# A change to a kernel

A Trainium2 kernel in Tile for eight cores. Each change is traced through the code before it is run; then its result is given, and at the end why.

## The inputs

From the reference program:

~~~python
kernel_name = 'mk_xattn_ffn_d1_seqx_r4_336b1c'
~~~

The reference program's inputs, by name, type and shape, before any split over the cores:

~~~text
x: bfloat16 [8, 256, 256]
ctx_1024: bfloat16 [8, 256, 256]
L0_xattn_W_q: bfloat16 [256, 256]
L0_xattn_W_k: bfloat16 [256, 256]
L0_xattn_W_v: bfloat16 [256, 256]
L0_xattn_b_v: bfloat16 [256]
L0_xattn_W_o: bfloat16 [256, 256]
L0_xattn_b_o: bfloat16 [256]
L0_ffn_wg: bfloat16 [256, 8]
L0_ffn_w1: bfloat16 [8, 256, 1024]
L0_ffn_b1: bfloat16 [8, 1024]
L0_ffn_w2: bfloat16 [8, 1024, 256]
L0_ffn_b2: bfloat16 [8, 256]
~~~

## The kernel

This version passes the check below.

~~~python
import contextlib
import numpy as np
import ml_dtypes
import concourse.bass as bass
from concourse import mybir
from concourse.libnrt import PhysicalAddress, get_dma_mask_from_physical, logical_to_physical_core_id
BF = mybir.dt.bfloat16
F32 = mybir.dt.float32
I32 = mybir.dt.int32
U32 = mybir.dt.uint32
ET = mybir.EngineType
ALU = mybir.AluOpType
ACT = mybir.ActivationFunctionType
AX = mybir.AxisListType
R8 = ("core_a", "core_b", "hbm")
NEG = -1.0e30
C_ID, C_ON, C_KR, A_END = 0, 128, 256, 258
C_N0, C_N1, C_T0, C_T1, M_END = 0, 128, 256, 384, 512
C_US, C_IO, C_E8, C_END = 0, 128, 640, 648
def input_shard_spec():
    return {"x": (R8, None, None), "ctx_1024": (R8, None, None)}
def _tables():
    p = np.arange(128)[:, None]
    f = np.arange(128)[None, :]
    a = np.zeros((128, A_END), np.float32)
    a[:, C_ID:C_ID + 128] = p == f
    a[:, C_KR] = -(p[:, 0] % 32 == 16).astype(np.float32)
    a[:, C_ON:C_ON + 128] = 1.0
    m = np.zeros((128, M_END), np.float32)
    c = np.zeros((128, C_END), np.float32)
    strict = np.where(f < p, 0.0, NEG)
    first = strict.copy()
    first[0, 0] = 0.0
    m[:, C_N0:C_N0 + 128] = first
    m[:, C_N1:C_N1 + 128] = strict
    m[:, C_T0:C_T0 + 128] = first.T
    m[:, C_T1:C_T1 + 128] = strict.T
    c[:, C_US:C_US + 128] = p < f
    c[:, C_IO:C_IO + 512] = np.arange(512)[None, :] - 256.0
    c[:, C_E8:C_E8 + 8] = np.arange(8)[None, :]
    rank = np.zeros((8, 128, 8), np.float32)
    for r in range(8):
        rank[r, :, :r] = 1.0
    bf = ml_dtypes.bfloat16
    return a.astype(bf), m.astype(bf), c.astype(bf), rank
def kernel(tc, ins, outs):
    nc = tc.nc
    out = outs[0]
    V, S, G, T = nc.vector, nc.scalar, nc.gpsimd, nc.tensor
    atab, mtab, ctab, rtab = _tables()
    atab = nc.inline_tensor(atab, "atab")
    mtab = nc.inline_tensor(mtab, "mtab")
    ctab = nc.inline_tensor(ctab, "ctab")
    rtab = nc.inline_tensor(rtab, "rtab")
    with contextlib.ExitStack() as es:
        cp = es.enter_context(tc.tile_pool(name="consts", bufs=1))
        wp = es.enter_context(tc.tile_pool(name="weights", bufs=1))
        ap = es.enter_context(tc.tile_pool(name="acts", bufs=1))
        tp = es.enter_context(tc.tile_pool(name="tmp", bufs=2))
        ps = es.enter_context(tc.tile_pool(name="ps", bufs=1, space=bass.MemoryType.PSUM))
        def big(name, shape=(128, 512), dt=F32):
            return ps.tile(list(shape), dt, tag="w", bufs=4, name=name)
        def ex(name, shape=(128, 512), dt=F32):
            return ps.tile(list(shape), dt, tag="e", bufs=2, name=name)
        def one(name, shape=(128, 512), dt=F32):
            return ps.tile(list(shape), dt, tag="q", bufs=2, name=name)
        S.preload_act_table_set("natural_log_exp_and_others")
        x_sb = ap.tile([128, 2, 256], BF, name="x_sb")
        c_sb = ap.tile([128, 2, 256], BF, name="c_sb")
        cta = cp.tile([128, A_END], BF, name="cta")
        mt = cp.tile([128, M_END], BF, name="mt")
        ct = cp.tile([128, C_END], BF, name="ct")
        wraw = {n: wp.tile([128, 2, 256], BF, name="w" + n) for n in "qkvo"}
        ld = lambda n: ins["L0_xattn_W_" + n][:, :].rearrange("(k p) f -> p k f", p=128)
        rt = cp.tile([128, 8], F32, name="rt")
        bob = cp.tile([128, 256], BF, name="bob")
        bvb = cp.tile([128, 256], BF, name="bvb")
        wg = wp.tile([128, 2, 8], BF, name="wg")
        b1p = cp.tile([128, 128], BF, name="b1p")
        boT = cp.tile([128, 2], BF, name="boT")
        b2sb = cp.tile([128, 256], BF, name="b2sb")
        G.memset(b2sb[:], 0.0)
        nc.sync.dma_start(out=x_sb[:], in_=ins["x"][0].rearrange("(a p) d -> p a d", p=128))
        nc.scalar.dma_start(out=c_sb[:], in_=ins["ctx_1024"][0].rearrange("(a p) d -> p a d", p=128))
        nc.sync.dma_start(out=cta[:], in_=atab[:, :])
        nc.sync.dma_start(out=wraw["q"][:], in_=ld("q"))
        nc.sync.dma_start(out=wraw["k"][:], in_=ld("k"))
        nc.sync.dma_start(out=mt[:], in_=mtab[:, :])
        nc.sync.dma_start(out=wg[:], in_=ins["L0_ffn_wg"][:, :].rearrange("(k p) e -> p k e", p=128))
        nc.sync.dma_start(out=wraw["v"][:], in_=ld("v"))
        nc.sync.dma_start(out=wraw["o"][:], in_=ld("o"))
        nc.sync.dma_start(out=bvb[:], in_=ins["L0_xattn_b_v"][:].unsqueeze(0).to_broadcast([128, 256]))
        nc.sync.dma_start(out=bob[:], in_=ins["L0_xattn_b_o"][:].unsqueeze(0).to_broadcast([128, 256]))
        nc.sync.dma_start(out=boT[:], in_=ins["L0_xattn_b_o"][:].rearrange("(k p) -> p k", p=128))
        nc.sync.dma_start(out=ct[:], in_=ctab[:, :])
        nc.sync.dma_start(out=b2sb[0:8, :], in_=ins["L0_ffn_b2"][:, :])
        nc.sync.dma_start(out=b1p[0:64, :], in_=ins["L0_ffn_b1"][:, :].rearrange("e (t p) -> (e t) p", p=128))
        w1, w2 = [], []
        for e in range(8):
            a = wp.tile([128, 2, 1024], BF, name=f"w1_{e}")
            b = wp.tile([128, 8, 256], BF, name=f"w2_{e}")
            w1.append(a)
            w2.append(b)
        def load_expert(e):
            nc.sync.dma_start(out=w1[e][:], in_=ins["L0_ffn_w1"][e].rearrange("(k p) h -> p k h", p=128))
            nc.sync.dma_start(out=w2[e][:], in_=ins["L0_ffn_w2"][e].rearrange("(k p) h -> p k h", p=128))
        for e in range(7):
            load_expert(e)
        ident = cta[:, C_ID:C_ID + 128]
        ones = cta[:, C_ON:C_ON + 128]
        ustrict = ct[:, C_US:C_US + 128]
        zz = cp.tile([128, 512], BF, name="zz")
        wqp = wp.tile([128, 2, 16, 32], BF, name="wqp")
        wkp = wp.tile([128, 2, 16, 32], BF, name="wkp")
        krow = cp.tile([128, 1], F32, name="krow")
        eps = cp.tile([128, 1], F32, name="eps")
        mpad = ap.tile([128, 2, 16, 32], BF, name="mpad")
        va = ap.tile([128, 2, 16, 17], BF, name="va")
        xn = ap.tile([128, 2, 256], BF, name="xn")
        cT = ap.tile([128, 2, 256], BF, name="cT")
        xT = ap.tile([128, 2, 256], BF, name="xT")
        kb = ap.tile([128, 4, 256], BF, name="kb")
        qb = ap.tile([128, 4, 256], BF, name="qb")
        qb2 = ap.tile([128, 4, 256], BF, name="qb2")
        pT = ap.tile([128, 3, 16, 128], BF, name="pT")
        mtmp = ap.tile([128, 2, 2, 2, 4], F32, name="mtmp")
        crow = cp.tile([1, 16], F32, name="crow")
        vtmp = ap.tile([128, 2, 256], F32, name="vtmp")
        xrT = ap.tile([128, 2, 256], BF, name="xrT")
        woT = wp.tile([128, 2, 256], BF, name="woT")
        wgo = wp.tile([128, 2, 2, 8], BF, name="wgo")
        wgc = wp.tile([128, 2, 8], F32, name="wgc")
        wgh = wp.tile([128, 2, 2, 8], BF, name="wgh")
        acc = ap.tile([128, 2, 256], F32, name="acc")
        x2 = ap.tile([128, 2, 256], BF, name="x2")
        at = ap.tile([128, 2, 256], BF, name="at")
        aT = ap.tile([128, 2, 256], BF, name="aT")
        rden = ap.tile([128, 2, 16], F32, name="rden")
        mx = ap.tile([128, 2, 8], F32, name="mx")
        b1T = cp.tile([128, 64], F32, name="b1T")
        idx = ap.tile([128, 2, 8], U32, name="idx")
        rs2 = ap.tile([128, 2], F32, name="rs2")
        nmr = ap.tile([128, 2], F32, name="nmr")
        nm = ap.tile([128, 2], F32, name="nm")
        V.memset(zz[:], 0.0)
        V.memset(wqp[:], 0.0)
        V.memset(eps[:], 1e-5)
        G.memset(wkp[:], 0.0)
        G.memset(mpad[:], 0.0)
        G.memset(va[:, :, :, 16:17], 1.0)
        G.memset(b1p[64:128, :], 0.0)
        G.memset(crow[:, 0:8], 1.0)
        G.memset(crow[:, 8:16], 0.0)
        pid = G.partition_id()
        G.dma_start(out=rt[:], in_=rtab[bass.ds(pid, 1), :, :].rearrange("o p r -> (o p) r"))
        vcopy = lambda o, i: V.tensor_copy(out=o, in_=i)
        scopy = lambda o, i: S.copy(out=o, in_=i)
        def mask4(c):
            return mt[:, c:c + 128].unsqueeze(1).to_broadcast([128, 4, 128])
        def transp_t(w, src, t):
            for k in range(2):
                T.transpose(w[:, k, :], src[:, t, k * 128:(k + 1) * 128], ident)
        sched = tc.manual_schedule(engines={ET.PE, ET.DVE, ET.Activation, ET.Pool})
        sched.__enter__()
        warm = big("warm")
        creg = {}
        for eng, et in ((T, ET.PE), (S, ET.Activation), (V, ET.DVE)):
            for v in (1, 2, 256):
                r = nc.alloc_register(et, f"c{v}_{et.name}")
                eng.reg_mov(r, v)
                creg[et, v] = r
        def dummy(n, cols=512):
            for i in range(n):
                T.matmul(warm[:, 0:cols], lhsT=zz[:, 0:128], rhs=zz[:, 0:cols], start=True, stop=True)
        dummy(5)
        mv1 = tp.tile([128, 2, 2], F32, name="mv1")
        st1 = [tp.tile([128, 6], F32, name=f"st1{t}", tag="st") for t in range(2)]
        for t in range(2):
            V.bn_stats(out=st1[t][:], in_=x_sb[:, t, :])
        for t in range(2):
            V.bn_aggr(out=mv1[:, t, :], in_=st1[t][:])
        rs1 = tp.tile([128, 2], F32, name="rs1")
        S.activation(out=rs1[:], in_=mv1[:, :, 1], func=ACT.Ln, bias=eps[:])
        S.activation(out=rs1[:], in_=rs1[:], func=ACT.Exp, scale=-0.5)
        cps_ = [ex(f"tpc{t}", (128, 2, 128), BF) for t in range(2)]
        for t in range(2):
            transp_t(cps_[t], c_sb, t)
        def xr_setup():
            xrp = big("xrp", (128, 2, 256), BF)
            for t in range(2):
                for k in range(2):
                    T.transpose(xrp[:, k, t * 128:(t + 1) * 128], x_sb[:, t, k * 128:(k + 1) * 128], ident)
            return xrp
        xrp = xr_setup()
        vcopy(cT[:, :, 0:128], cps_[0][:])
        scopy(cT[:, :, 128:256], cps_[1][:])
        S.activation(out=wqp[:, :, :, 0:16], in_=wraw["q"][:].rearrange("p k (h c) -> p k h c", c=16), func=ACT.Copy, scale=0.25)
        V.tensor_copy(out=krow[:], in_=cta[:, C_KR:C_KR + 1])
        V.tensor_copy(out=wkp[:, :, :, 0:16], in_=wraw["k"][:].rearrange("p k (h c) -> p k h c", c=16))
        for t in range(2):
            V.tensor_scalar(out=xn[:, t, :], in0=x_sb[:, t, :], scalar1=mv1[:, t, 0:1], scalar2=rs1[:, t:t + 1], op0=ALU.subtract, op1=ALU.mult)
        kps = [big(f"kps{i}") for i in range(2)]
        for q in range(1):
            for k in range(2):
                T.matmul(kps[q // 2][:, (q % 2) * 256:(q % 2 + 1) * 256], lhsT=wkp[:, k, 4 * q:4 * q + 4, :].rearrange("p h c -> p (h c)"), rhs=cT[:, k, :], start=(k == 0), stop=(k == 1))
        xps_ = [ex(f"tpx{t}", (128, 2, 128), BF) for t in range(2)]
        for t in range(2):
            transp_t(xps_[t], xn, t)
            (scopy if t else vcopy)(xT[:, :, t * 128:(t + 1) * 128], xps_[t][:])
        qps = [one(f"qps{i}", (128, 2, 256)) for i in range(2)]
        for q in range(1, 4):
            for k in range(2):
                T.matmul(kps[q // 2][:, (q % 2) * 256:(q % 2 + 1) * 256], lhsT=wkp[:, k, 4 * q:4 * q + 4, :].rearrange("p h c -> p (h c)"), rhs=cT[:, k, :], start=(k == 0), stop=(k == 1))
        for q in range(4):
            for k in range(2):
                T.matmul(qps[q // 2][:, q % 2, :], lhsT=wqp[:, k, 4 * q:4 * q + 4, :].rearrange("p h c -> p (h c)"), rhs=xT[:, k, :], start=(k == 0 and q % 2 == 0), stop=(k == 1), skip_group_check=True)
        S.activation(out=kb[:, 0:2, :].rearrange("p q t -> p (q t)"), in_=kps[0][:], func=ACT.Identity, bias=krow[:])
        V.tensor_scalar(out=kb[:, 2:4, :].rearrange("p q t -> p (q t)"), in0=kps[1][:], scalar1=krow[:], scalar2=None, op0=ALU.add)
        scopy(xrT[:], xrp[:])
        V.tensor_copy(out=qb[:, 0:2, :], in_=qps[0][:])
        S.copy(out=qb[:, 2:4, :], in_=qps[1][:])
        def vproj():
            vps = ex("vps", (128, 2, 256))
            for t in range(2):
                for k in range(2):
                    T.matmul(vps[:, t], lhsT=cT[:, k, t * 128:(t + 1) * 128], rhs=wraw["v"][:, k, :], start=(k == 0), stop=(k == 1))
            scopy(vtmp[:], vps[:])
            G.tensor_tensor(out=va[:, :, :, 0:16], in0=vtmp[:].rearrange("p t (h c) -> p t h c", c=16), in1=bvb[:].rearrange("p (h c) -> p h c", c=16).unsqueeze(1).to_broadcast([128, 2, 16, 16]), op=ALU.add)
        def pair(tiles, lhs, rhs, jp, mask):
            for q in range(4):
                for j2 in range(2):
                    P = slice(64 * jp + 32 * j2, 64 * jp + 32 * j2 + 32)
                    T.matmul(tiles[j2][:, q * 128:(q + 1) * 128], lhsT=lhs(P, q), rhs=rhs(P, q), start=(q == 0 or mask is None), stop=(mask is None), skip_group_check=True)
            if mask is not None:
                for j2 in range(2):
                    T.matmul(tiles[j2][:], lhsT=ident, rhs=mask4(mask), start=False, stop=True, skip_group_check=True)
            return [w[:].rearrange("p (q i) -> p q i", q=4) for w in tiles]
        def sunit(nm, t, jt, jp, mask):
            return pair([big(f"{nm}{jp}{j2}") for j2 in range(2)], lambda P, q: qb[P, q, t * 128:(t + 1) * 128], lambda P, q: kb[P, q, jt * 128:(jt + 1) * 128], jp, mask)
        def tunit(blk, kt, t, jp, mask, al):
            us = pair([al(f"t{blk}{jp}{j2}") for j2 in range(2)], lambda P, q: kb[P, q, kt * 128:(kt + 1) * 128], lambda P, q: qb2[P, q, t * 128:(t + 1) * 128], jp, mask)
            for j2 in range(2):
                S.activation(out=pT[:, blk].rearrange("p (q j) i -> p j q i", j=4)[:, 2 * jp + j2], in_=us[j2], func=ACT.Exp)
        mx4 = mpad[:].rearrange("p t (q j) c -> p t j q c", j=4)
        def addmax(t, jp, eng):
            P = slice(64 * jp, 64 * jp + 64)
            for q in range(4):
                T.matmul(qps[q // 2][P, q % 2, t * 128:(t + 1) * 128], lhsT=mpad[:, t, 4 * q + 2 * jp:4 * q + 2 * jp + 2, :].rearrange("p h c -> p (h c)"), rhs=ident, start=False, stop=True, skip_group_check=True)
            for i in range(2):
                eng(qb2[P, 2 * i:2 * i + 2, t * 128:(t + 1) * 128], qps[i][P, :, t * 128:(t + 1) * 128])
        def rmax(dst, u):
            V.tensor_reduce(out=dst, in_=u, axis=AX.X, op=ALU.max)
        def s0(jp):
            return sunit("s0_", 0, 0, jp, C_N0)
        def s1(jt, jp):
            return sunit(f"s1{jt}_", 1, jt, jp, C_N1 if jt else None)
        def max0(jp, us):
            for j2 in range(2):
                rmax(mx4[:, 0, 2 * jp + j2, :, 16], us[j2])
        def max1(jt, jp, us):
            for j2 in range(2):
                rmax(mtmp[:, jp, jt, j2], us[j2])
        def both1(jp):
            V.tensor_tensor(out=mx4[:, 1, 2 * jp:2 * jp + 2, :, 16], in0=mtmp[:, jp, 0], in1=mtmp[:, jp, 1], op=ALU.max)
        def t0(jp, al):
            tunit(0, 0, 0, jp, C_T0, al)
        def t1(jp, al):
            tunit(1, 0, 1, jp, None, al)
        def t2(jp, al):
            tunit(2, 1, 1, jp, C_T1, al)
        def small_setup():
            wsum = big("wsum", (128, 8))
            for k in range(2):
                T.matmul(wsum[:], lhsT=ones, rhs=wg[:, k, :], start=(k == 0), stop=(k == 1))
            V.scalar_tensor_tensor(out=wgc[:], in0=wsum[:].unsqueeze(1).to_broadcast([128, 2, 8]), scalar=-1.0 / 256, in1=wg[:], op0=ALU.mult, op1=ALU.add)
            V.tensor_copy(out=wgh[:, 0], in_=wgc[:])
            V.tensor_tensor(out=wgh[:, 1], in0=wgc[:], in1=wgh[:, 0], op=ALU.subtract)
        def wo_setup():
            wop = ex("wop", (128, 2, 256), BF)
            for t in range(2):
                for k in range(2):
                    T.transpose(wop[:, k, t * 128:(t + 1) * 128], wraw["o"][:, t, k * 128:(k + 1) * 128], ident)
            scopy(woT[:], wop[:])
        gTe = ap.tile([128, 2, 128], BF, name="gTe")
        every = [ap.tile([128, 8, 256], BF, name=f"every{t}") for t in range(2)]
        vproj()
        wo_setup()
        small_setup()
        u = s0(0)
        max0(0, u)
        G.memset(gTe[:], 0.0)
        for t in range(2):
            G.memset(every[t][:], 0.0)
        u = s0(1)
        max0(1, u)
        u = s1(0, 0)
        max1(0, 0, u)
        addmax(0, 0, scopy)
        u = s1(1, 0)
        max1(1, 0, u)
        both1(0)
        addmax(0, 1, scopy)
        u = s1(0, 1)
        max1(0, 1, u)
        t0(0, ex)
        addmax(1, 0, scopy)
        u = s1(1, 1)
        max1(1, 1, u)
        both1(1)
        t1(0, big)
        t0(1, ex)
        addmax(1, 1, vcopy)
        t2(0, big)
        avp = {0: one("avp0")}
        lps = [avp[0][:, 304:312]]
        wgb = big("wgp")
        wgp = wgb[:, 0:16].rearrange("p (k e) -> p k e", k=2)
        for k in range(2):
            for i in range(4):
                kd, hl = i % 2, i // 2
                T.matmul(wgp[:, k], lhsT=woT[:, kd, k * 128:(k + 1) * 128], rhs=wgh[:, hl, kd, :], start=(i == 0 and k == 0), stop=(i == 3), skip_group_check=True)
        T.matmul(wgb[:, 16:80], lhsT=b1p[:], rhs=ident[:, 0:64], start=False, stop=True, skip_group_check=True)
        V.tensor_copy(out=wgo[:, 0], in_=wgp)
        V.tensor_tensor(out=wgo[:, 1], in0=wgp, in1=wgo[:, 0], op=ALU.subtract)
        V.tensor_copy(out=b1T[:], in_=wgb[:, 16:80])
        t1(1, ex)
        t2(1, big)
        avp[1] = one("avp1")
        lps.append(avp[1][:, 304:312])
        def lps0(t):
            for i in range(4):
                kd, hl = i % 2, i // 2
                T.matmul(lps[t], lhsT=xrT[:, kd, t * 128:(t + 1) * 128], rhs=wgh[:, hl, kd, :], start=(i == 0), stop=False, skip_group_check=True)
                T.matmul(lps[t], lhsT=boT[:, kd:kd + 1].to_broadcast([128, 128]), rhs=wgh[:, hl, kd, :], start=False, stop=False, skip_group_check=True)
        for i in range(2):
            T.matmul(avp[0][:], lhsT=zz[:, 0:128], rhs=zz[:], start=True, stop=True, skip_group_check=True)
        lps0(0)
        lps0(1)
        def dummy3(n):
            for i in range(n):
                T.matmul(dm[:], lhsT=zz[:, 0:128], rhs=zz[:], start=True, stop=True, skip_group_check=True)
        def av(t, js):
            a = avp[t]
            for j in js:
                for q in range(4):
                    h = 4 * q + j
                    o = a[:, h * 17:h * 17 + 17]
                    if t == 0:
                        T.matmul(o, lhsT=pT[:, 0, h, :], rhs=va[:, 0, h, :], start=False, stop=True, skip_group_check=True)
                    else:
                        T.matmul(o, lhsT=pT[:, 1, h, :], rhs=va[:, 0, h, :], start=False, stop=False, skip_group_check=True)
                        T.matmul(o, lhsT=pT[:, 2, h, :], rhs=va[:, 1, h, :], start=False, stop=True, skip_group_check=True)
        def norm(t):
            av4 = avp[t][:, 0:272].rearrange("p (h c) -> p h c", c=17)
            V.reciprocal(out=rden[:, t, :], in_=av4[:, :, 16])
            V.tensor_tensor(out=at[:, t].rearrange("p (h c) -> p h c", c=16), in0=av4[:, :, 0:16], in1=rden[:, t, :].unsqueeze(2).to_broadcast([128, 16, 16]), op=ALU.mult)
        def attT(t, eng):
            w = ex(f"tpa{t}", (128, 2, 128), BF)
            transp_t(w, at, t)
            eng(aT[:, :, t * 128:(t + 1) * 128], w[:])
        ow = {}
        def oproj0(t):
            w = ow[t] = big(f"ow{t}", (128, 2, 256))
            T.matmul(w[:, 0], lhsT=ident, rhs=x_sb[:, t], start=True, stop=False)
            T.matmul(w[:, 0], lhsT=ident, rhs=bob[:], start=False, stop=False)
        def oproj(t):
            for k in range(2):
                T.matmul(ow[t][:, 0], lhsT=aT[:, k, t * 128:(t + 1) * 128], rhs=wraw["o"][:, k, :], start=False, stop=(k == 1))
        def logits(t):
            for i in range(4):
                k, hl = i % 2, i // 2
                T.matmul(lps[t], lhsT=aT[:, k, t * 128:(t + 1) * 128], rhs=wgo[:, hl, k, :], start=False, stop=(i == 3), skip_group_check=True)
            V.max(out=mx[:, t, :], in_=lps[t])
            V.max_index(out=idx[:, t, :], in_max=mx[:, t, :], in_values=lps[t])
        mv2 = tp.tile([128, 2, 2], F32, name="mv2")
        def stats(t):
            st = tp.tile([128, 6], F32, name=f"st2{t}", tag="st")
            V.bn_stats(out=st[:], in_=ow[t][:, 0])
            V.bn_aggr(out=mv2[:, t, :], in_=st[:])
            if t == 0:
                G.tensor_scalar(out=nm[:, t:t + 1], in0=mv2[:, t, 0:1], scalar1=-1.0, scalar2=None, op0=ALU.mult)
            S.activation(out=rs2[:, t:t + 1], in_=mv2[:, t, 1:2], func=ACT.Ln, bias=eps[:])
            S.activation(out=rs2[:, t:t + 1], in_=rs2[:, t:t + 1], func=ACT.Exp, scale=-0.5)
        def norm2(t):
            S.activation(out=nmr[:, t:t + 1], in_=nm[:, t:t + 1], func=ACT.Copy, scale=rs2[:, t:t + 1])
            S.activation(out=x2[:, t], in_=ow[t][:, 0], func=ACT.Identity, scale=rs2[:, t:t + 1], bias=nmr[:, t:t + 1])
        call = ap.tile([128, 8, 16], F32, name="call")
        cstack = contextlib.ExitStack()
        cc = cstack.enter_context(tc.collective(replica_groups=[list(range(8))], shared_outs=[call[:]], sems=1))
        av(0, range(4))
        norm(0)
        av(1, (0, 1))
        dm = ex("dm")
        av(1, (2, 3))
        norm(1)
        dummy3(2)
        attT(0, scopy)
        oproj0(0)
        attT(1, scopy)
        logits(0)
        oproj(0)
        oproj0(1)
        stats(0)
        logits(1)
        oproj(1)
        def bank(name, tag, bufs, shape=(128, 2, 256), dt=F32):
            return ps.tile(list(shape), dt, tag={"h": "w", "d": "e", "y": "q"}[tag], bufs=bufs, name=name)
        e8 = ct[:, C_E8:C_E8 + 8].unsqueeze(1).unsqueeze(1).to_broadcast([128, 2, 2, 8])
        msk = ap.tile([128, 2, 2, 8], BF, name="msk")
        m12 = ap.tile([128, 2, 8], BF, name="m12")
        cum = ap.tile([128, 2, 2, 8], BF, name="cum")
        i4 = idx[:, :, 0:2].rearrange("p t k -> p k t").unsqueeze(3).to_broadcast([128, 2, 2, 8])
        stats(1)
        norm2(0)
        V.tensor_tensor(out=msk[:], in0=e8, in1=i4, op=ALU.is_equal)
        V.tensor_tensor(out=cum[:], in0=e8, in1=i4, op=ALU.is_gt)
        V.tensor_tensor(out=m12[:], in0=msk[:, 0], in1=msk[:, 1], op=ALU.add)
        yy = [bank(f"y{i}", "y", 2) for i in range(2)]
        for y in yy:
            T.matmul(y[:].rearrange("p a b -> p (a b)"), lhsT=zz[:, 0:128], rhs=zz[:], start=True, stop=True)
        ra = ex("ra")
        cb = ex("cb")
        lq = ra[:, 16:48].rearrange("p (k t e) -> p k t e", k=2, t=2)
        for k in range(2):
            for t in range(2):
                T.matmul(cb[:, 0:8], lhsT=ones, rhs=msk[:, k, t, :], start=(k == 0 and t == 0), stop=(k == 1 and t == 1), skip_group_check=True)
        for t in range(2):
            T.matmul(cb[:, 16:32], lhsT=ones, rhs=msk[:, :, t, :], start=(t == 0), stop=(t == 1), skip_group_check=True)
        for k in range(2):
            for t in range(2):
                T.matmul(cb[:, 8:16], lhsT=ones, rhs=cum[:, k, t, :], start=(k == 0 and t == 0), stop=(k == 1 and t == 1), skip_group_check=True)
        for k in range(2):
            T.matmul(ra[:, 8:16], lhsT=ones, rhs=msk[:, k, 0, :], start=(k == 0), stop=False, skip_group_check=True)
        for t in range(2):
            for k in range(2):
                T.matmul(ra[:, t * 8:t * 8 + 8], lhsT=ustrict, rhs=msk[:, k, t, :], start=False, stop=(k == 1), skip_group_check=True)
        T.matmul(ra[:, 16:48], lhsT=ustrict, rhs=msk[:].rearrange("p k t e -> p (k t e)"), start=True, stop=False, skip_group_check=True)
        T.matmul(lq[:, :, 1, :], lhsT=ones, rhs=msk[:, :, 0, :], start=False, stop=True, skip_group_check=True)
        for i in range(3):
            T.matmul(yy[1][:].rearrange("p a b -> p (a b)"), lhsT=zz[:, 0:128], rhs=zz[:], start=True, stop=True)
        lsel = ap.tile([128, 2, 8], F32, name="lsel")
        pe_ = [[ap.tile([128, 256], BF, name=f"pe{t}_{e}") for e in range(8)] for t in range(2)]
        def onehot(e):
            for t in range(2):
                o, i = pe_[t][e][:], ct[:, C_IO:C_IO + 256]
                if e >= 2:
                    o, i = (z.shape_from_register(V.shape_register(e)) for z in (o, i))
                V.tensor_scalar(out=o, in0=i, scalar1=lsel[:, t, e:e + 1], scalar2=None, op0=ALU.is_equal)
        ni = ap.tile([1, 16], I32, name="ni")
        V.tensor_tensor(out=ni[:], in0=cb[0:1, 0:16], in1=crow[:], op=ALU.max)
        V.scalar_tensor_tensor(out=lsel[:], in0=m12[:], scalar=-256.0, in1=ra[:, 0:16].rearrange("p (t e) -> p t e", t=2), op0=ALU.mult, op1=ALU.add)
        V.tensor_scalar(out=x2[:, 1], in0=ow[1][:, 0], scalar1=mv2[:, 1, 0:1], scalar2=rs2[:, 1:2], op0=ALU.subtract, op1=ALU.mult)
        onehot(0)
        offc = ap.tile([128, 24], F32, name="offc")
        V.tensor_copy(out=offc[:], in_=cb[:, 8:32])
        lp = ap.tile([128, 2, 2, 8], F32, name="lp")
        V.tensor_copy(out=lp[:], in_=lq)
        onehot(1)
        why = "counts and prefix sums of the 512 local assignments"
        offv = None
        for eng, et in ((T, ET.PE), (S, ET.Activation), (V, ET.DVE)):
            _, nv = nc.values_load_multi_w_load_instructions(ni[0:1, 0:8], [et], min_val=1, max_val=256, skip_runtime_bounds_check_because=why)
            o1, o2, o256 = (creg[et, v] for v in (1, 2, 256))
            if et == ET.PE:
                pnv = nv
            for g in range(2):
                if et != ET.PE:
                    eng.move_shape([eng.shape_register(8 + 4 * g + i) for i in range(4)], [[(o1, nv[4 * g + i]), (o256, o2), (o1, o1), (o1, o1)] for i in range(4)])
            if True:
                for g in range(2):
                    eng.move_shape([eng.shape_register(4 * g + i) for i in range(4)], [[(o1, nv[4 * g + i]), (o1, o1), (o1, o1), (o1, o1)] for i in range(4)])
            if et == ET.Activation:
                _, offv = nc.values_load_multi_w_load_instructions(ni[0:1, 8:16], [et], min_val=0, max_val=512, skip_runtime_bounds_check_because=why)
        _, offw = nc.values_load_multi_w_load_instructions(ni[0:1, 15:16], [ET.DVE], min_val=0, max_val=512, skip_runtime_bounds_check_because=why)
        onehot(2)
        cnt = ap.tile([128, 16], F32, name="cnt")
        G.tensor_copy(out=cnt[:], in_=offc[:, 8:24])
        df = ap.tile([128, 2], F32, name="df")
        rr = ap.tile([128, 2, 2], F32, name="rr")
        g1 = ap.tile([128, 2, 2], F32, name="g1")
        prod = ap.tile([128, 2, 2, 2, 8], F32, name="prod")
        ro = ap.tile([128, 2, 8], F32, name="ro")
        slot = ap.tile([128, 2, 2, 2], F32, name="slot")
        cw = ap.tile([128, 8, 16], F32, name="cw")
        gk = ap.tile([128, 2, 2], F32, name="gk")
        gm = ap.tile([128, 2, 2, 512], BF, name="gm")
        gte = ap.tile([128, 2, 8], BF, name="gte")
        def addtree(z, n):
            while n > 1:
                n //= 2
                G.tensor_tensor(out=z(0, n), in0=z(0, n), in1=z(n, 2 * n), op=ALU.add)
        (recv,) = cc.sems
        inc = cc.remote_dma_broadcast_einops(call[:], cnt[:], remote_sem=recv, repeat="R p f -> S p R f")
        G.memset(w1[7][0:1, 0, 0:1], 0.0)
        load_expert(7)
        G.tensor_tensor(out=df[:], in0=mx[:, :, 1], in1=mx[:, :, 0], op=ALU.subtract)
        G.tensor_tensor(out=df[:], in0=df[:], in1=rs2[:], op=ALU.mult)
        G.tensor_tensor(out=ro[:], in0=lsel[:], in1=offc[:, 0:8].unsqueeze(1).to_broadcast([128, 2, 8]), op=ALU.add)
        G.tensor_tensor(out=prod[:, 0], in0=msk[:], in1=ro[:].unsqueeze(1).to_broadcast([128, 2, 2, 8]), op=ALU.mult)
        addtree(lambda a, b: prod[:, 0, :, :, a:b], 8)
        for t in range(2):
            G.tensor_scalar(out=pe_[t][7][:], in0=ct[:, C_IO:C_IO + 256], scalar1=lsel[:, t, 7:8], scalar2=None, op0=ALU.is_equal)
        cc.wait_inc(recv, inc, acquire=[call[:]])
        cstack.close()
        G.tensor_tensor(out=cw[:], in0=call[:], in1=rt[:].unsqueeze(2).to_broadcast([128, 8, 16]), op=ALU.mult)
        G.tensor_tensor(out=cw[:, :, 8:16], in0=cw[:, :, 8:16], in1=call[:, :, 0:8], op=ALU.add)
        addtree(lambda a, b: cw[:, a:b], 8)
        G.tensor_tensor(out=prod[:, 1], in0=lp[:], in1=cw[:, 0].rearrange("p (k e) -> p k e", k=2).unsqueeze(2).to_broadcast([128, 2, 2, 8]), op=ALU.add)
        G.tensor_tensor(out=prod[:, 1], in0=prod[:, 1], in1=msk[:], op=ALU.mult)
        addtree(lambda a, b: prod[:, 1, :, :, a:b], 8)
        G.tensor_scalar(out=gk[:], in0=prod[:, 1, :, :, 0], scalar1=512.0, scalar2=None, op0=ALU.is_lt)
        def gates():
            S.activation(out=rr[:, 1, :], in_=df[:], func=ACT.Exp)
            V.tensor_scalar(out=rr[:, 0, :], in0=rr[:, 1, :], scalar1=1.0, scalar2=None, op0=ALU.add)
            V.reciprocal(out=g1[:, 0, :], in_=rr[:, 0, :])
            V.tensor_tensor(out=g1[:, 1, :], in0=g1[:, 0, :], in1=rr[:, 1, :], op=ALU.mult)
            G.tensor_tensor(out=gk[:], in0=gk[:], in1=g1[:], op=ALU.mult)
            G.tensor_tensor(out=prod[:, 1], in0=msk[:], in1=gk[:].unsqueeze(3).to_broadcast([128, 2, 2, 8]), op=ALU.mult)
            G.tensor_tensor(out=gte[:], in0=prod[:, 1, 0], in1=prod[:, 1, 1], op=ALU.add)
        def gmat(t, k):
            V.tensor_scalar(out=gm[:, t, k, :], in0=ct[:, C_IO:C_IO + 512], scalar1=prod[:, 0, k, t, 0:1], scalar2=gk[:, k, t:t + 1], op0=ALU.is_equal, op1=ALU.mult)
            if k:
                V.tensor_tensor(out=gm[:, t, 0], in0=gm[:, t, 0], in1=gm[:, t, 1], op=ALU.add)
        xd = [ap.tile([128, 2, 256], BF, name=f"xd{e}") for e in range(8)]
        yT = [ap.tile([128, 768], BF, name=f"yT{m}") for m in range(2)]
        hT = [[ap.tile([128, 2, 256], BF, name=f"hT{i}_{hp}") for hp in range(4)] for i in range(2)]
        r1 = lambda eng, a, e: a.shape_from_register(eng.shape_register(e))
        r2 = lambda eng, a, e: a.shape_from_register(eng.shape_register(8 + e))
        def dispatch(e):
            d = bank(f"d{e}", "d", 2)
            for m in range(2):
                for t in range(2):
                    T.matmul(r1(T, d[:, m], e), lhsT=x2[:, t, m * 128:(m + 1) * 128], rhs=r1(T, pe_[t][e][:], e), start=(t == 0), stop=(t == 1), skip_group_check=True)
            if e in (0, 3, 5):
                S.activation(out=r2(S, xd[e][:], e), in_=r2(S, d[:], e), func=ACT.Copy)
            else:
                V.tensor_copy(out=r2(V, xd[e][:], e), in_=r2(V, d[:], e))
        def layer1(e):
            for hp in range(4):
                h = bank(f"h{e}_{hp}", "h", 4)
                c = e * 8 + 2 * hp
                pb = hp >= 2
                if pb:
                    sel = ident[:, c:c + 2].unsqueeze(2).to_broadcast([128, 2, 256])
                    T.matmul(r2(T, h[:], e), lhsT=b1p[:], rhs=sel.shape_from_register(T.shape_register(16 + e)), start=True, stop=False, skip_group_check=True)
                for j in range(2):
                    ht = 2 * hp + j
                    for k in range(2):
                        T.matmul(r1(T, h[:, j], e), lhsT=w1[e][:, k, ht * 128:(ht + 1) * 128], rhs=r1(T, xd[e][:, k], e), start=(k == 0 and not pb), stop=(k == 1), skip_group_check=True)
                if pb:
                    if hp % 2:
                        S.activation(out=r2(S, hT[e % 2][hp][:], e), in_=r2(S, h[:], e), func=ACT.Relu)
                    else:
                        V.tensor_scalar(out=r2(V, hT[e % 2][hp][:], e), in0=r2(V, h[:], e), scalar1=0.0, scalar2=None, op0=ALU.max)
                    continue
                for j in range(2):
                    o, b = hT[e % 2][hp][:, j], b1T[:, c + j:c + j + 1]
                    if hp % 2:
                        S.activation(out=r1(S, o, e), in_=r1(S, h[:, j], e), func=ACT.Relu, bias=b)
                    else:
                        V.tensor_scalar(out=r1(V, o, e), in0=r1(V, h[:, j], e), scalar1=b, scalar2=0.0, op0=ALU.add, op1=ALU.max)
        def layer2(e, yb=None):
            ys = [yy[e % 2][:, 0], yb if yb is not None else yy[e % 2][:, 1]]
            for m in range(2):
                for ht in range(8):
                    T.matmul(r1(T, ys[m][:], e), lhsT=w2[e][:, ht, m * 128:(m + 1) * 128], rhs=r1(T, hT[e % 2][ht // 2][:, ht % 2], e), start=(ht == 0), stop=(ht == 7), skip_group_check=True)
            for m in range(2) if e != 6 else (1, 0):
                if ys[m] is yb:
                    V.tensor_copy(out=yT[m][:, bass.ds(offw[0], 256)], in_=yb[:])
                else:
                    S.activation(out=yT[m][:, bass.ds(offv[e], 256)], in_=ys[m][:], func=ACT.Copy)
        gT = ap.tile([128, 4, 256], BF, name="gT")
        dispatch(0)
        for t in range(2):
            scopy(acc[:, t], ow[t][:, 0])
        dispatch(1)
        o1, o2, o256 = (creg[ET.PE, v] for v in (1, 2, 256))
        for g in range(2):
            T.move_shape([T.shape_register(8 + 4 * g + i) for i in range(4)], [[(o1, pnv[4 * g + i]), (o256, o2), (o1, o1), (o1, o1)] for i in range(4)])
            T.move_shape([T.shape_register(16 + 4 * g + i) for i in range(4)], [[(0, pnv[4 * g + i]), (o1, o2), (o1, o1), (o1, o1)] for i in range(4)])
        onehot(3)
        layer1(0)
        dispatch(2)
        onehot(4)
        gp = [None, None]
        def gtrans(t, tag):
            gp[t] = bank(f"gp{t}", tag, 2, (128, 1024), BF)
            for st in range(4):
                T.transpose(gp[t][:, st * 128:(st + 1) * 128], gm[:, t, 0, st * 128:(st + 1) * 128], ident)
            T.transpose(gp[t][0:8, 512:640], gte[:, t, :], ident)
        def gcopy(t, eng):
            eng(gT[:, :, t * 128:(t + 1) * 128], gp[t][:, 0:512].rearrange("p (s c) -> p s c", s=4))
            eng(gTe[0:8, t, :], gp[t][0:8, 512:640])
        for e in range(8):
            if e + 3 < 8:
                dispatch(e + 3)
            if e + 5 < 7:
                onehot(e + 5)
            if e + 1 < 8:
                layer1(e + 1)
            if e == 2:
                gates()
            if e == 3:
                gmat(0, 0)
            if e == 4:
                gmat(0, 1)
            if e == 5:
                gmat(1, 0)
            if e == 6:
                gmat(1, 1)
            if e == 7:
                yb = bank("yb", "d", 2, (128, 256))
                T.matmul(yb[:], lhsT=zz[:, 0:128], rhs=zz[:, 0:256], start=True, stop=True, skip_group_check=True)
            layer2(e, yb if e == 7 else None)
        gtrans(0, "d")
        gcopy(0, scopy)
        gtrans(1, "y")
        ysl = ap.tile([128, 4, 256], BF, name="ysl")
        for st in range(4):
            yp = bank(f"yp{st}", "h", 4, (128, 256), BF)
            for m in range(2):
                T.transpose(yp[:, m * 128:(m + 1) * 128], yT[m][:, st * 128:(st + 1) * 128], ident)
            (scopy if st % 2 else vcopy)(ysl[:, st], yp[:])
        vcopy(gT[:, :, 128:256], gp[1][:, 0:512].rearrange("p (s c) -> p s c", s=4))
        scopy(gTe[0:8, 1, :], gp[1][0:8, 512:640])
        fin = [ap.tile([128, 256], BF, name=f"fin{t}") for t in range(2)]
        for t in range(2):
            comb = bank(f"comb{t}", "d", 2, (128, 256))
            for st in range(4):
                T.matmul(comb[:], lhsT=gT[:, st, t * 128:(t + 1) * 128], rhs=ysl[:, st], start=(st == 0), stop=False)
            T.matmul(comb[:], lhsT=gTe[:, t, :], rhs=b2sb[:], start=False, stop=True)
            V.tensor_tensor(out=fin[t][:], in0=comb[:], in1=acc[:, t], op=ALU.add)
            (nc.sync if t else nc.scalar).dma_start(out=out[0, t * 128:(t + 1) * 128, :], in_=fin[t][:])
        sched.__exit__(None, None, None)
        with tc.collective(replica_groups=[list(range(8))], shared_outs=[every[0][:], every[1][:]], sems=4) as cc:
            for arm in tc.SwitchCoreId([ET.Pool], n=256):
                rank = arm.logical % 8
                chip = [logical_to_physical_core_id(arm.logical - rank + r, arm.node_id_4, trn_type="TRN2") for r in range(8)]
                masks = [get_dma_mask_from_physical(p, chip[0]) for p in chip]
                root = PhysicalAddress.from_phys(chip[0])
                for c in range(4 if rank else 0):
                    t, P = c // 2, slice(64 * (c % 2), 64 * (c % 2) + 64)
                    cc.remote_dma(every[t][P, rank], fin[t][P], remote_sem=cc.sems[c], pid=root.pnc, routing_id=root.rid, dma_engine_mask=masks[rank])
                if rank == 0:
                    cc.wait_entry_barrier(synchronizes=[])
                    for c in range(4):
                        t, P = c // 2, slice(64 * (c % 2), 64 * (c % 2) + 64)
                        cc.wait_inc(cc.sems[c], sum(m.bit_count() for m in masks[1:]), acquire=[every[t][P]])
        for c in range(4):
            t, p = c // 2, 64 * (c % 2)
            (nc.scalar if c % 2 else nc.sync).dma_start(out=out[1:8, t * 128 + p:t * 128 + p + 64, :].rearrange("r p d -> p r d"), in_=every[t][p:p + 64, 1:8])
~~~

## The check

Each version is built for the chip and then run in the instruction-level simulator with its race detector on. The run must end, and the outputs must be finite and agree with the reference within bounds. A version can fail by a data race, a semaphore race, a deadlock, NaN or inf, wrong values, a read of memory that it has not written, or a refusal by the build. The simulator fills memory that was never written with NaN and refuses most reads of bytes that still belong to an earlier tile. Tile gives a tile its slot at its first write; tiles of one tag take their slots in the order in which the code first writes them, while other ready work may be reordered; a deadlock over slots is found when the kernel is built.

## Change 1, to the kernel above

~~~diff
--- before.py
+++ after.py
@@ -517,10 +517,10 @@
             G.tensor_tensor(out=gk[:], in0=gk[:], in1=g1[:], op=ALU.mult)
             G.tensor_tensor(out=prod[:, 1], in0=msk[:], in1=gk[:].unsqueeze(3).to_broadcast([128, 2, 2, 8]), op=ALU.mult)
             G.tensor_tensor(out=gte[:], in0=prod[:, 1, 0], in1=prod[:, 1, 1], op=ALU.add)
-        def gmat(t, k):
-            V.tensor_scalar(out=gm[:, t, k, :], in0=ct[:, C_IO:C_IO + 512], scalar1=prod[:, 0, k, t, 0:1], scalar2=gk[:, k, t:t + 1], op0=ALU.is_equal, op1=ALU.mult)
-            if k:
-                V.tensor_tensor(out=gm[:, t, 0], in0=gm[:, t, 0], in1=gm[:, t, 1], op=ALU.add)
+        def gmat(eng, t, k):
+            eng.tensor_scalar(out=gm[:, t, k, :], in0=ct[:, C_IO:C_IO + 512], scalar1=prod[:, 0, k, t, 0:1], scalar2=gk[:, k, t:t + 1], op0=ALU.is_equal, op1=ALU.mult)
+        def gadd(t):
+            V.tensor_tensor(out=gm[:, t, 0], in0=gm[:, t, 0], in1=gm[:, t, 1], op=ALU.add)
         xd = [ap.tile([128, 2, 256], BF, name=f"xd{e}") for e in range(8)]
         yT = [ap.tile([128, 768], BF, name=f"yT{m}") for m in range(2)]
         hT = [[ap.tile([128, 2, 256], BF, name=f"hT{i}_{hp}") for hp in range(4)] for i in range(2)]
@@ -583,14 +583,13 @@
         dispatch(2)
         onehot(4)
         gp = [None, None]
-        def gtrans(t, tag):
-            gp[t] = bank(f"gp{t}", tag, 2, (128, 1024), BF)
-            for st in range(4):
+        def gtrans(t, sts):
+            for st in sts:
                 T.transpose(gp[t][:, st * 128:(st + 1) * 128], gm[:, t, 0, st * 128:(st + 1) * 128], ident)
+        def getrans(t):
             T.transpose(gp[t][0:8, 512:640], gte[:, t, :], ident)
-        def gcopy(t, eng):
+        def gtcopy(t, eng):
             eng(gT[:, :, t * 128:(t + 1) * 128], gp[t][:, 0:512].rearrange("p (s c) -> p s c", s=4))
-            eng(gTe[0:8, t, :], gp[t][0:8, 512:640])
         for e in range(8):
             if e + 3 < 8:
                 dispatch(e + 3)
@@ -601,27 +600,34 @@
             if e == 2:
                 gates()
             if e == 3:
-                gmat(0, 0)
+                gmat(V, 0, 0)
+                gmat(G, 1, 0)
+                gmat(G, 1, 1)
             if e == 4:
-                gmat(0, 1)
+                gmat(V, 0, 1)
             if e == 5:
-                gmat(1, 0)
+                gadd(0)
             if e == 6:
-                gmat(1, 1)
+                gadd(1)
             if e == 7:
                 yb = bank("yb", "d", 2, (128, 256))
-                T.matmul(yb[:], lhsT=zz[:, 0:128], rhs=zz[:, 0:256], start=True, stop=True, skip_group_check=True)
             layer2(e, yb if e == 7 else None)
-        gtrans(0, "d")
-        gcopy(0, scopy)
-        gtrans(1, "y")
+        gp[0] = bank("gp0", "d", 2, (128, 1024), BF)
+        getrans(0)
+        gtrans(0, range(4))
+        scopy(gTe[0:8, 0, :], gp[0][0:8, 512:640])
+        gtcopy(0, vcopy)
+        gp[1] = bank("gp1", "y", 2, (128, 1024), BF)
+        gtrans(1, range(3))
         ysl = ap.tile([128, 4, 256], BF, name="ysl")
         for st in range(4):
             yp = bank(f"yp{st}", "h", 4, (128, 256), BF)
             for m in range(2):
                 T.transpose(yp[:, m * 128:(m + 1) * 128], yT[m][:, st * 128:(st + 1) * 128], ident)
             (scopy if st % 2 else vcopy)(ysl[:, st], yp[:])
-        vcopy(gT[:, :, 128:256], gp[1][:, 0:512].rearrange("p (s c) -> p s c", s=4))
+        gtrans(1, (3,))
+        getrans(1)
+        gtcopy(1, vcopy)
         scopy(gTe[0:8, 1, :], gp[1][0:8, 512:640])
         fin = [ap.tile([128, 256], BF, name=f"fin{t}") for t in range(2)]
         for t in range(2):
~~~

### Trace

1. The diff, hunk by hunk.
 - `gmat` gains an engine argument, and its `k` branch moves into `gadd(t)`. Touched: `gm`, `ct`, `prod`, `gk`, all SBUF.
 - `gtrans` now takes a list of `st`, the gate transpose becomes `getrans`, and `gcopy` becomes `gtcopy` without the `gTe` copy. Touched: `gm`, `gte`, `ident`, `gp[t]`, `gT`, `gTe`.
 - In the expert loop, `gmat(G, 1, 0)` and `gmat(G, 1, 1)` run on Pool at e == 3. `gadd(0)` is at 5 and `gadd(1)` at 6. The matmul that wrote zeros to all 256 columns of `yb` is removed (tag "e", PSUM).
 - In the tail, `gp0` stays on tag "e" and `gp1` on tag "q". The transposes of `gp1` are split around the `yp` loop, and the engines of the `gT`/`gTe` copies change.

2. Are the new Pool instructions legal? `eng.tensor_scalar(out=gm[:, t, k, :], in0=ct[:, C_IO:C_IO + 512], scalar1=prod[:, 0, k, t, 0:1], scalar2=gk[:, k, t:t + 1], ...)` has only SBUF operands, so the ban on Pool touching PSUM is not met. Both scalars are F32 [128,1]. The same form with `is_equal` and a pointer scalar is already used on Pool for `pe_[t][7]`. Legal on what is printed.

3. Are their inputs written in time? `prod[:, 0, ..., 0]` is finished by `addtree(lambda a, b: prod[:, 0, ...], 8)` on Pool, before the collective wait. `gk` is scaled by `g1` in `gates()` at e == 2, again on Pool. The later `prod` write in `gates` goes to `prod[:, 1]`, another half. Consecutive Pool instructions are no barrier between cores, but each core reads its own partitions here, and Tile tracks the tile dependency. The order holds.

4. Is the sum complete before the transposes? Trip 3: V writes gm[0,0]; Pool writes gm[1,0] and gm[1,1]. Trip 4: V writes gm[0,1]. Trip 5: `gadd(0)` reads gm[0,0] and gm[0,1]. Trip 6: `gadd(1)` waits through Tile for Pool's two writes. `gtrans` comes after trip 7. Every operand has its writer earlier in the code, and Pool has nothing queued that waits on V's `gadd`, so no cycle forms.

5. Slots of tag "e", two buffers. The order of first writes near the end is d5, d6, d7, then `yb`, `gp0`, `comb0`, `comb1`. The dispatch calls sit at trip e for d(e+3), so d6 is written in trip 3 and d7 in trip 4; both are copied to `xd` in the same dispatch. `yb` therefore takes the slot d6 leaves, and `gp0` the slot of d7. `yb`'s first write used to be the removed matmul. It is now the first m = 1 matmul in `layer2(7)`, still on TensorE before `getrans(0)`. The order of first writes is unchanged, so no slot deadlock arises from it.

6. Who now writes `yb`? In `layer2(7, yb)`, `ys = [yy[1][:, 0], yb]`. For m = 1 the eight matmuls write `r1(T, ys[m][:], e)`. Shape register 7 was loaded by `move_shape` with `[(o1, nv[4 * g + i]), (o1, o1), ...]`, so the innermost count is `nv[7]`, the number of local assignments to expert 7. All eight `ht` matmuls use that same shape. Columns 0..nv[7]-1 are written and no others.

7. Who reads `yb`? `V.tensor_copy(out=yT[m][:, bass.ds(offw[0], 256)], in_=yb[:])`. The source is the full [128, 256], without `shape_from_register`. Columns nv[7]..255 are read. In the version before, `T.matmul(yb[:], lhsT=zz[:, 0:128], rhs=zz[:, 0:256], start=True, ...)` had written all 256 as zero first, and that line is gone. Does any other instruction write those columns under the name `yb`? None in the code.

8. Can nv[7] be 256? `ni` counts `msk` over 256 local tokens, two choices each, 512 assignments in all. A count of 256 for one expert needs every token of the core to choose it; the mean is 64. With an illustrative nv[7] = 64, columns 64..255 are 192 columns, 768 bytes per partition, not written by this tile. Drawn random inputs leave a gap on practically any core.

9. What do those bytes hold? The slot held d6, which was itself written only for nv[6] columns per half, and before that d4, d2 and so on, with `ra`, `cb` and the fully written `dm` among earlier users of the tag. They hold finite data of earlier tiles. The Trainium skill's PSUM page says that `first_mm` clears only the written bits of the zero region, not the data, so `start=True` in `layer2` does not blank the rest.

10. Would the values matter? Expert 7 is last, so its offset plus its count is 512 when its count is at least 1. The stale columns land in `yT[1]` from column 512 on, and the `yp` transposes read only `st * 128` up to 512. The result would be insensitive to them. That does not settle the check, because the copy itself reads bytes still belonging to an earlier tile, and the simulator refuses such a read.

11. Does the same happen for `yy`? `yy[0]` and `yy[1]` are written in full by `for y in yy:` with `zz[:]`, and later experts only overwrite parts of the same tile. The full reads `ys[m][:]` by ScalarE stay within bytes written by that tile. This closes for every expert except the `yb` half of expert 7.

12. The tail. `getrans(0)` writes gp0 columns 512..639 on 8 partitions; `gtrans(0, range(4))` writes 0..511; the two copies read exactly those. For `gp1`, st 0..2 come before the `yp` loop, st 3 and `getrans(1)` after, then both copies. These bf16 transposes do not accumulate, so splitting costs nothing. `gp1` needs the slot of `yy0`, last read in `layer2(6)`, already past. ScalarE and VectorE both read the gp0 bank, and Tile serializes same-bank accesses of two engines. Nothing fails here.

13. Weighing. The Pool move and the tail split close. The removed zero fill leaves the full-width `in_=yb[:]` reading columns of an earlier tile, on every schedule and for any nv[7] below 256. This is met in `layer2(7)`, before the outputs. Neither a wrong value nor a NaN would be expected ahead of it. The forecast is a refused read of stale PSUM bytes.

Verdict before the run: it reads memory that it has not written, or goes out of bounds (chance of passing: 6 in 100).

### Result

The version read memory that it had not written, or went out of bounds.

~~~text
concourse.bass_interp.WorkerFailure: Worker process crashed during simulation: 1 (exit code 1), 2 (exit code 1), 3 (exit code 1), 4 (exit code 1), 5 (exit code 1), 6 (exit code 1), 7 (exit code 1), 8 (exit code 1)
Worker 1 raised RuntimeError: Attempt to read data for psum tensor yb_1268 (id: 90) accessed memory that's potentially conflicting with
- dm_578 (line 64, id: 41)
- tpa1_606 (line 64, id: 44)
- d6_1066 (line 407, 
~~~

## Trying a fix

Steps 6, 7 and 9 found this fault. The message's `yb_1268` (id 90) is the tile read in full by `in_=yb[:]`; `dm_578` (41), `tpa1_606` (44) and `d6_1066` are earlier tag "e" tiles. The list is cut within d6's line. The removed zero fill must return.

~~~diff
--- before.py
+++ after.py
@@ -612,4 +612,5 @@
             if e == 7:
                 yb = bank("yb", "d", 2, (128, 256))
+                T.matmul(yb[:], lhsT=zz[:, 0:128], rhs=zz[:, 0:256], start=True, stop=True, skip_group_check=True)
             layer2(e, yb if e == 7 else None)
         gp[0] = bank("gp0", "d", 2, (128, 1024), BF)
~~~

The fill writes all 256 columns of `yb` before `layer2(7)` overwrites the first `nv[7]`, so the full-width copy reads only bytes of its own tile. It adds no tile and leaves the slot order as in the passing kernel. The remaining risk is what the first fault hid: the two Pool `gmat` calls or the split of `gp1`. Both keep their writers ahead of their readers, with slots free in time, so a pass is likely. Chance of passing: 92 in 100.

The patched version passed the check.

The pass confirms that the restored zero fill ends the refused read; the patched version was not run on a chip. The patch gives up only the removal of that matmul; the rest of the change stays. It meets the rule of the check, but changes no output: the zeros it adds land only in columns of `yT[1]` that nothing reads. "The removed zero fill must return" is too strong: all 256 columns need a write, or the copy has to read fewer. `yy` is already filled in full, so it needs no mending.

## Why change 1 failed

The deciding rule is the stated check: most reads of bytes that still belong to an earlier tile are refused, this `tensor_copy` among them, even where the values are later discarded. Before the change, the matmul from `zz` gave every column of `yb` a write of its own.

By the code, only the check meets this fault: the stale columns are copied but never used. When expert 7 has no assignment its offset is 512, so in that case too its columns land beyond what the `yp` transposes read. A chip was not run.

The trace in hindsight. Steps 6 and 7 decided it. The counts in step 8 (512 assignments, 192 columns, 768 bytes) and the slot of d6 in steps 5 and 9 hold. Step 10's claim that the `yp` transposes never read the stale columns also recounts correctly.

Step 4 is false in "Pool has nothing queued that waits on V's `gadd`": Pool later issues `cc.remote_dma` of `fin`, which depends on it through `gT` and `comb`. Those sends come after all the compute, so its finding of no cycle stands. Step 1 is inexact in saying that the engines of the `gT`/`gTe` copies change: only the `gT` copy of t = 0 moves, from ScalarE to VectorE. Step 6 is inexact in calling nv[7] the number of local assignments: the `max` with `crow` lifts a count of zero to 1, and the gap of unwritten columns remains. Step 2's precedent is narrower than "the same form": `pe_[t][7]` has one pointer scalar, while `gmat` has two.

The patched version keeps the Pool `gmat`, the `gadd` placement and the split `gp1` transposes, which settles them for the simulator only.

To carry over. When a change removes a full-width zero fill before matmuls whose width comes from a shape register, compare the columns those matmuls write with the columns the evacuating copy reads, even if the extra columns are later discarded.
